# A change to a kernel

A Trainium2 kernel in raw Bass. Each change is traced through the code before it is run; then its result is given, and at the end why.

## The inputs

From the reference program:

~~~python
kernel_name = 'mk_xattn_ffn_d1_seqx_r4_ad5c67'
~~~

The reference program's inputs, by name, type and shape:

~~~text
x: float32 [16, 256, 256]
ctx_1024: float32 [16, 256, 256]
L0_xattn_Wq: float32 [256, 256]
L0_xattn_bq: float32 [256]
L0_xattn_Wk: float32 [256, 256]
L0_xattn_bk: float32 [256]
L0_xattn_Wv: float32 [256, 256]
L0_xattn_bv: float32 [256]
L0_xattn_Wo: float32 [256, 256]
L0_xattn_bo: float32 [256]
L0_ffn_clip_x: float32 [1]
L0_ffn_clip_down: float32 [1]
L0_ffn_w_gate: float32 [704, 256]
L0_ffn_w_up: float32 [704, 256]
L0_ffn_w_down: float32 [256, 704]
~~~

## The kernel

This version passes the check below. Parts that the changes do not touch are left out, as marked.

~~~python
from contextlib import ExitStack
import concourse.bass as bass
from concourse import mybir
FP32, BF16 = mybir.dt.float32, mybir.dt.bfloat16
ACT, ALU, AX = mybir.ActivationFunctionType, mybir.AluOpType, mybir.AxisListType
RMAX = bass.bass_isa.ReduceOp.max
P = 128
NB, N, C = 16, 256, 256
H, D = 16, 16
I = 704
IB = (I + P - 1) // P
IP = IB * P
I_LAST = I - (IB - 1) * P
KC = C // P
NT = N // P
W = NT * C
# ... lines 17 to 24 left out
QMAX = 127.0
MAGIC = 12582912.0
STEPS = NB + 4
LOOP_FROM, LOOP_TO = 4, NB - 2
class Batch:
    def __init__(self, i, off):
        self.i, self.off = i, off
        self.parity = off % 2
        self.active = i is not None or 0 <= off < NB
    def num(self, per, k=0):
        return per * self.off + k if self.i is None else self.i * (2 * per) + (per * self.off + k)
    def turn(self, per, k=0):
        return per * (self.off // 2) + k if self.i is None else self.i * per + (per * (self.off // 2) + k)
def wait(eng, sem, value):
    if isinstance(value, int) and value <= 0:
# ... lines 40 to 46 stand in the diff
        step(i, 1)
# ... lines 48 to 54 stand in the diff
        def sb(name, shape, dt):
            return es.enter_context(nc.sbuf_tensor(name, shape, dt))
        def sem(name):
            return es.enter_context(nc.semaphore(name))
# ... lines 59 to 74 left out
        v_sb = [carve(W) for _ in range(2)]
        x_sb = [tiles(carve(W)) for _ in range(2)]
        c_sb = [tiles(carve(W)) for _ in range(2)]
        xhat = tiles(carve(W))
        xT = tiles(carve(KC * N))
        cT = tiles(carve(KC * N))
        q_f, k_f = carve(KC * N), carve(KC * N)
        rest = carve(KC * N)
        q_p = carve(3 * KC * N // 2).bitcast(BF16).rearrange("p (r t) -> p r t", r=3)
        k_p = carve(3 * KC * N // 2).bitcast(BF16).rearrange("p (r t) -> p r t", r=3)
        oT = carve(4 * N).rearrange("p (g t) -> p g t", g=4)
        on = tiles(carve(W))
        attT = tiles(carve(KC * N))
        y_sb = tiles(carve(W))
        x2 = sb("x2", [P, NB * W], FP32)
# ... lines 90 to 92 left out
        def stage(words):
            a = yT[:, at[0]:at[0] + words]
            at[0] += words
            assert at[0] <= KC * TOK
            return a
# ... lines 98 to 108 stand in the diff
        diag = sb("diag", [P, KC, P], FP32)
        magic = sb("magic", [P, 1], FP32)
        minus_half = sb("minus_half", [P, NT], FP32)
        eps = sb("eps", [P, NT], FP32)
        zeros = sb("zeros", [P, NT, HALF], FP32)
        bq_c = sb("bq_c", [P, KC], FP32)
        bq4 = sb("bq4", [P, KC], FP32)
        bk_c = sb("bk_c", [P, KC], FP32)
        bv_r = sb("bv_r", [P, C], FP32)
        bo_r = sb("bo_r", [P, C], FP32)
        clips = sb("clips", [P, 2], FP32)
        clip_e = sb("clip_e", [P, 2], FP32)
        clip_s = sb("clip_s", [P, 2], FP32)
        w_max = sb("w_max", [P, 2 * IB + KC], FP32)
        w_scale = sb("w_scale", [P, 2 * IB + KC], FP32)
        w_inv = sb("w_inv", [P, 2 * IB + KC], FP32)
        d_row = sb("d_row", [P, C], FP32)
# ... lines 126 to 130 left out
        raw1 = sb("raw1", [P, NT, 6], FP32)
        mv1 = sb("mv1", [P, NT, 2], FP32)
        ve1 = sb("ve1", [P, NT], FP32)
        rstd1 = sb("rstd1", [P, NT], FP32)
        raw2 = sb("raw2", [P, NT, 6], FP32)
        mv2 = sb("mv2", [P, NT, 2], FP32)
        ve2 = sb("ve2", [P, NT], FP32)
        rstd2 = sb("rstd2", [P, NT], FP32)
        rec = sb("rec", [P, NT, H], FP32)
        y_max = sb("y_max", [P, NB], FP32)
# ... lines 141 to 155 left out
        bank = [es.enter_context(nc.psum_tensor(f"bank{n}", [P, 512], FP32)) for n in range(8)]
        S, ST, PV, M = bank[0:2], bank[2:4], bank[4:6], bank[6:8]
        q_dram = nc.dram_tensor("q_parts", [P, NB, 3, KC, N], BF16, kind="Internal").ap()
        k_dram = nc.dram_tensor("k_parts", [P, NB, 3, KC, N], BF16, kind="Internal").ap()
        x_v = x.rearrange("b (t p) c -> p b t c", p=P)
        c_v = ctxt.rearrange("b (t p) c -> p b t c", p=P)
        out_v = out.rearrange("b (t p) c -> p (b t) c", p=P)
# ... lines 163 to 171 stand in the diff
        xhat_done, xb_done = sem("xhat_done"), sem("xb_done")
        xT_done, xT_evac, cT_done, cT_evac = sem("xT_done"), sem("xT_evac"), sem("cT_done"), sem("cT_evac")
        q_done, q_evac, k_done, k_evac = sem("q_done"), sem("q_evac"), sem("k_done"), sem("k_evac")
        v_done, v_evac, vp_done = sem("v_done"), sem("v_evac"), sem("vp_done")
        q_part, q_split, k_part, k_split = sem("q_part"), sem("q_split"), sem("k_part"), sem("k_split")
        qk_written = sem("qk_written")
        stack_loaded = [[sem(f"stack_loaded{p}{n}") for n in range(2)] for p in range(2)]
        s_done, max_done = sem("s_done"), sem("max_done")
        m_hi, m_split, mT_done, m_evac = sem("m_hi"), sem("m_split"), sem("mT_done"), sem("m_evac")
        m_placed = [[sem(f"m_placed{p}{n}") for n in range(2)] for p in range(2)]
        st_done, exp_done, pv_done, oT_evac = sem("st_done"), sem("exp_done"), sem("pv_done"), sem("oT_evac")
        oTt_done, rec_done, on_done = sem("oTt_done"), sem("rec_done"), sem("on_done")
        att_done, att_evac, wo_done, x2_done = sem("att_done"), sem("att_evac"), sem("wo_done"), sem("x2_done")
        ln2_raw, ln2_mv, ln2_var, ln2_rstd = sem("ln2_raw"), sem("ln2_mv"), sem("ln2_var"), sem("ln2_rstd")
        y_done, y_maxed, yT_done, yT_evac = sem("y_done"), sem("y_maxed"), sem("yT_done"), sem("yT_evac")
# ... lines 187 to 189 left out
        ht_ready, hu_ready, hq_ready = sem("ht_ready"), sem("hu_ready"), sem("hq_ready")
        down_done, scaled_done, added_done = sem("down_done"), sem("scaled_done"), sem("added_done")
        out_written = [sem(f"out_written{n}") for n in range(2)]
# ... lines 193 to 195 left out
        def _(sp):
            for w, dst in zip(W_NAMES, nat):
                sp.dma_start(dst, w.rearrange("(m p) c -> p m c", p=P)).then_inc(attn_w_loaded, 16)
            def load_x(b):
                wait(sp, xhat_done, b.num(1, -1))
# ... lines 201 to 206 stand in the diff
            load_x(Batch(None, 0))
            sp.dma_start(bq_c[:, :], bq.rearrange("(m p) -> p m", p=P), allow_slow_non_contiguous=True).then_inc(consts_loaded, 16)
            sp.dma_start(bk_c[:, :], bk.rearrange("(m p) -> p m", p=P), allow_slow_non_contiguous=True).then_inc(consts_loaded, 16)
            sp.dma_start(bv_r[:, :], bv.partition_broadcast(P)).then_inc(consts_loaded, 16)
            sp.dma_start(bo_r[:, :], bo.partition_broadcast(P)).then_inc(consts_loaded, 16)
            sp.dma_start(clips[:, 0:1], clip_x.partition_broadcast(P)).then_inc(consts_loaded, 16)
            sp.dma_start(clips[:, 1:2], clip_down.partition_broadcast(P)).then_inc(consts_loaded, 16)
            for w, dst in ((w_gate, gu_nat[0]), (w_up, gu_nat[1])):
                full = (IB - 1) * P
                sp.dma_start(dst[:, 0:IB - 1, :], w[0:full, :].rearrange("(m p) c -> p m c", p=P)).then_inc(ffn_w_loaded, 16)
                sp.dma_start(dst[0:I_LAST, IB - 1, :], w[full:I, :]).then_inc(ffn_w_loaded, 16)
# ... lines 218 to 229 left out
            def place_max(b, half, loads_next=None):
                wait(sp, m_evac, b.num(2, half + 1))
                hs = slice(HALF * half, HALF * half + HALF)
                for part in range(2):
                    r = SPLIT_ROWS + part
                    if part and loads_next:
                        parts_written(loads_next)
                    sp.dma_start(QS[b.parity][r:r + 1, hs, :],
# ... lines 238 to 247 stand in the diff
                    parts_written(L)
                if L.active:
                    wait(sp, st_done, L.num(H, HALF - 2 * H))
                    load_stack(L, 0)
                if A.active:
                    wait(sp, q_split, A.num(1, 1))
# ... lines 254 to 276 left out
        def _(pool):
# ... lines 278 to 298 left out
            def rstd(b, mv_done, mv, ve, var_done, out_, last_use, done):
                wait(pool, mv_done, b.num(1, 1))
                pool.tensor_tensor(ve[:, :], mv[:, :, 1], eps[:, :], ALU.add).then_inc(var_done, 1)
                pool.wait_ge(var_done, b.num(1, 1))
                wait(pool, last_use, b.num(1))
                pool.tensor_tensor(out_[:, :], ve[:, :], minus_half[:, :], ALU.pow).then_inc(done, 1)
            def split3(b, evac, f, parts, part_done, split_done):
                pool.wait_ge(evac, b.num(1, 1))
                pool.tensor_tensor(rest, f, parts[:, 0, :], ALU.subtract)
                pool.tensor_tensor(parts[:, 1, :], f, parts[:, 0, :], ALU.subtract).then_inc(part_done, 1)
                pool.wait_ge(part_done, b.num(1, 1))
# ... lines 310 to 325 stand in the diff
                    for t in range(NT):
                        last = pool.tensor_tensor(VP[B.parity][:, t, :, 0:D],
                                                  v_sb[B.parity][:, t * C:t * C + C].rearrange("p (h d) -> p h d", h=H),
                                                  bv_r[:, :].rearrange("p (h d) -> p h d", h=H), ALU.add)
                    last.then_inc(vp_done, 1)
                if A.active:
# ... lines 332 to 337 stand in the diff
                    rstd(D_, ln2_mv, mv2, ve2, ln2_var, rstd2, y_done, ln2_rstd)
            run_steps(pool, step)
            for n in range(2):
                pool.wait_ge(col_ready, n + 1)
# ... lines 342 to 351 left out
        def _(act):
            def evac_weights(w):
                act.wait_ge(wt_transposed, w + 1)
                nc.scalar.activation(WT[:, w, :, :].rearrange("p k c -> p (k c)"), bank[w][:, :], ACT.Copy)\
                    .then_inc(wt_copied, 1)
            for w in range(4):
                evac_weights(w)
            act.wait_ge(consts_loaded, 96)
# ... lines 360 to 370 stand in the diff
                wait(act, oTt_done, b.num(2))
                nc.scalar.activation(oT[:, 2 * half:2 * half + 2, :].rearrange("p g t -> p (g t)"), PV[half][:, :], ACT.Copy)\
                    .then_inc(oT_evac, 1)
            def evac_qk(b, done, src, dst, parts, last_use, scale, bias, evac):
                act.wait_ge(done, b.num(1, 1))
                wait(act, last_use, b.num(1))
                wait(act, qk_written, b.num(32))
                for to in (dst, parts[:, 0, :]):
                    for m in range(KC):
                        last = nc.scalar.activation(to[:, m * N:m * N + N], src[:, m * N:m * N + N], ACT.Identity,
# ... lines 381 to 412 stand in the diff
            def quant_y(c):
                wait(act, yu_ready, c.num(1))
                nc.scalar.activation(y_t[:, :].rearrange("p (k t) -> p k t", k=KC), yT_v[:, :, bass.ds(c.num(CH), CH)],
                                     ACT.Identity, scale=a_inv[0][:, :], bias=magic[:, :]).then_inc(yt_ready, 1)
            def gate_chunk(i, u, more):
# ... lines 418 to 420 left out
                for b in range(IB):
# ... lines 422 to 424 left out
                    nc.scalar.activation(silu[n % 2], bank[2 * (n % 4)][:, :], ACT.Silu,
                                         scale=gu_scale[:, b:b + 1]).then_inc(silu_done, 1)
# ... lines 427 to 437 left out
            def quant_h(i, u):
                c = Batch(i, u)
                wait(act, hu_ready, c.num(1))
                nc.scalar.activation(h_t.rearrange("p (b t) -> p b t", b=IB), h_all[:, :, bass.ds(c.num(CH), CH)],
                                     ACT.Identity, scale=a_inv[1][:, :], bias=magic[:, :]).then_inc(ht_ready, 1)
# ... lines 443 to 448 left out
        def _(dve):
            own = [0]
            def own_step(ins):
# ... lines 452 to 506 stand in the diff
                last.then_inc(raw_done, 1)
            def aggregate(raw, mv, mv_done):
                for t in range(NT):
                    last = nc.vector.bn_aggr(mv[:, t, :], raw[:, t, :])
                last.then_inc(mv_done, 1)
            def normalise(dst, src, mv, rs):
                for t in range(NT):
                    last = nc.vector.tensor_scalar(dst[:, t, :], src[:, t, :], mv[:, t, 0:1], rs[:, t:t + 1],
# ... lines 515 to 532 stand in the diff
                            wait(dve, m_split, B.num(2, -2))
                        dve.wait_ge(s_done, B.num(H, h + 1))
# ... lines 535 to 584 stand in the diff
                dve.wait_ge(all_reduced, n + 1)
                own_step(nc.vector.tensor_scalar(a_scale[n][:, :], g_max[n][:, :], clip_s[:, n:n + 1], 1.0 / QMAX,
                                                 ALU.mult, ALU.mult))
            dve.wait_ge(y_maxed, NB)
            activation_scale(0, y_max[:, :])
            nc.vector.tensor_scalar(gu_scale[:, :], w_scale[:, 0:2 * IB], a_scale[0][:, :], None, ALU.mult)
            nc.vector.reciprocal(a_inv[0][:, :], a_scale[0][:, :]).then_inc(scale_ready, 1)
# ... lines 592 to 657 left out
        def _(pe):
            pe.wait_ge(idents_ready, 2)
            pe.wait_ge(attn_w_loaded, 64)
            for w in range(4):
                for m in range(KC):
                    for k in range(KC):
# ... lines 664 to 711 stand in the diff
                if g % 2 == 0:
                    wait(pe, oT_evac, b.num(2, half - 1))
                if g == 0:
                    pe.wait_ge(vp_done, b.num(1, 1))
                pe.wait_ge(exp_done, b.num(H, 4 * g + 4))
                for t in range(NT):
                    for j in range(4):
                        h = 4 * g + j
                        last = nc.tensor.matmul(PV[half][32 * j:32 * j + 32, (g % 2) * N:(g % 2) * N + N],
                                                VP[b.parity][:, t, h, :], PT[h % PT_RING][:, t * N:t * N + N],
                                                start=(t == 0), stop=(t == NT - 1), skip_group_check=True)
# ... lines 723 to 734 stand in the diff
                            pe.wait_ge(stack_loaded[B.parity][h // HALF], B.turn(192, 192))
                        wait(pe, max_done, B.num(H, h - 1))
                        q, k = QS[B.parity], KS[B.parity]
                        for t in range(NT):
# ... lines 739 to 741 left out
                    if C_.active:
                        if h % HALF == 0:
                            pe.wait_ge(m_placed[C_.parity][h // HALF], C_.turn(32, 32))
                        wait(pe, exp_done, C_.num(H, h - 1))
                        q, k = QS[C_.parity], KS[C_.parity]
                        for t in range(NT):
# ... lines 748 to 818 stand in the diff
                c = Batch(i, u)
                pe.wait_ge(yq_ready, c.num(1, 1))
                for b in range(IB):
# ... lines 822 to 868 left out
~~~

## The check

Each version is built for the chip and then run in the instruction-level simulator with its race detector on. The run must end, and the outputs must be finite and agree with the reference within bounds. A version can fail by a data race, a semaphore race, a deadlock, NaN or inf, wrong values, a read of memory that it has not written, or a refusal by the build. The simulator fills memory that was never written with NaN and refuses most reads of bytes that still belong to an earlier tile. The race detector takes semaphore waits and drains, with what follows from them, as order. Queue order serves between TensorE's matmuls and transposes, except in the row-tile case below; on another engine it does not order a compute instruction's write after an earlier compute instruction's read, whatever the distance. It also counts as data races, when nothing orders them, two engines on one PSUM bank and 32-partition quadrant, reads included; two matmuls from different row tiles of one tiling mode into one bank and quadrant; and two Pool instructions in which different Q7 cores both read or both write the same 16 partitions, the cores being counted from each operand's start partition. A wait on an engine's compute instruction covers its earlier compute instructions. Most reads of SBUF or PSUM bytes last written under another tensor's name are refused, padding included.

## Change 1, to the kernel above

~~~diff
--- before.py
+++ after.py
@@ -40,7 +40,7 @@
         return
     eng.wait_ge(sem, value)
 def run_steps(eng, step):
-    for s in range(LOOP_FROM):
+    for s in range(-1, LOOP_FROM):
         step(None, s)
     with eng.Fori(LOOP_FROM // 2, LOOP_TO // 2) as i:
         step(i, 0)
@@ -48,7 +48,7 @@
     for s in range(LOOP_TO, STEPS):
         step(None, s)
 def stages(i, s):
-    return [Batch(i, s - lag) for lag in range(5)]
+    return [Batch(i, s - lag) for lag in range(-1, 5)]
 def build(nc, x, ctxt, wq, bq, wk, bk, wv, bv, wo, bo, clip_x, clip_down, w_gate, w_up, w_down, out):
     es = ExitStack()
     with es:
@@ -98,11 +98,13 @@
         nat = [stage(KC * C).rearrange("p (m c) -> p m c", m=KC) for _ in range(4)]
         gu_nat = [stage(IB * C).rearrange("p (m c) -> p m c", m=IB) for _ in range(2)]
         d_nat = stage(KC * IP).rearrange("p (m c) -> p m c", m=KC)
-        quant = stage(IB * C)
+        spare = NB * W - 2 * IB * C - 3 * IB * C // 2
+        quant = [x2[:, spare + n * IB * C:spare + (n + 1) * IB * C] for n in range(2)] + [stage(IB * C)]
+        spare += 2 * IB * C
+        n_int = [x2[:, spare + n * IB * C // 2:spare + (n + 1) * IB * C // 2].bitcast(BF16) for n in range(3)]
         WT = sb("WT", [P, 4, KC, C], FP32)
         gu_int = [sb(f"gu_int{n}", [P, KC, IP], BF16) for n in range(2)]
         d_int = sb("d_int", [P, IB, C], BF16)
-        n_int = sb("n_int", [P, IB * C], BF16)
         ident = sb("ident", [P, P], FP32)
         ident16 = sb("ident16", [P, P], BF16)
         ones = sb("ones", [P, P], FP32)
@@ -163,9 +165,10 @@
         attn_w_loaded, ffn_w_loaded, consts_loaded = sem("attn_w_loaded"), sem("ffn_w_loaded"), sem("consts_loaded")
         zeroed, idents_ready, clip_exp = sem("zeroed"), sem("idents_ready"), sem("clip_exp")
         vec_step = sem("vec_step")
+        w_inv_ready, w_rounded = sem("w_inv_ready"), sem("w_rounded")
         int_ready, int_transposed, int_copied = sem("int_ready"), sem("int_transposed"), sem("int_copied")
         wt_transposed, wt_copied = sem("wt_transposed"), sem("wt_copied")
-        diag_ready, d_row_done, setup_done, bq_ready = sem("diag_ready"), sem("d_row_done"), sem("setup_done"), sem("bq_ready")
+        diag_ready, d_row_done, bq_ready = sem("diag_ready"), sem("d_row_done"), sem("bq_ready")
         x_loaded = [sem(f"x_loaded{n}") for n in range(2)]
         c_loaded = [sem(f"c_loaded{n}") for n in range(2)]
         ln1_raw, ln1_mv, ln1_var, ln1_rstd = sem("ln1_raw"), sem("ln1_mv"), sem("ln1_var"), sem("ln1_rstd")
@@ -201,6 +204,7 @@
                 wait(sp, xb_done, b.num(1, -1))
                 sp.dma_start(x_sb[b.parity], x_v[:, bass.ds(b.num(1), 1), :, :].rearrange("p o t c -> p (o t) c"))\
                     .then_inc(x_loaded[b.parity], 16)
+            def load_c(b):
                 wait(sp, cT_done, b.num(1, -1))
                 sp.dma_start(c_sb[b.parity], c_v[:, bass.ds(b.num(1), 1), :, :].rearrange("p o t c -> p (o t) c"))\
                     .then_inc(c_loaded[b.parity], 16)
@@ -238,10 +242,12 @@
                                  m_row[b.parity][half][HALF * part:HALF * part + HALF, :])\
                         .then_inc(m_placed[b.parity][half], 16)
             def step(i, s):
-                A, L, B, C_, _ = stages(i, s)
-                ahead = Batch(i, s + 1)
+                N_, A, L, B, C_, _ = stages(i, s)
+                ahead = Batch(i, s + 2)
                 if ahead.active:
                     load_x(ahead)
+                if N_.active:
+                    load_c(N_)
                 if C_.active:
                     place_max(C_, 1, L if L.active else None)
                 elif L.active:
@@ -310,16 +316,9 @@
                 pool.tensor_tensor(parts[:, 2, :], rest, parts[:, 1, :], ALU.subtract).then_inc(split_done, 1)
                 pool.wait_ge(split_done, b.num(1, 1))
             def step(i, s):
-                A, L, B, C_, D_ = stages(i, s)
+                N_, A, L, B, C_, D_ = stages(i, s)
                 if C_.active:
                     split_max(C_, 1)
-                if A.active:
-                    rstd(A, ln1_mv, mv1, ve1, ln1_var, rstd1, xhat_done, ln1_rstd)
-                    pool.wait_ge(x_loaded[A.parity], A.turn(16, 16))
-                    if i is None and s == 0:
-                        pool.wait_ge(consts_loaded, 96)
-                    pool.tensor_tensor(x2[:, bass.ds(A.num(W), W)].rearrange("p (t c) -> p t c", t=NT), x_sb[A.parity],
-                                       bo_r[:, :].unsqueeze(1).broadcast_to([P, NT, C]), ALU.add).then_inc(xb_done, 1)
                 if B.active:
                     pool.wait_ge(v_evac, B.num(1, 1))
                     wait(pool, pv_done, B.num(4, -4))
@@ -332,6 +331,13 @@
                     split3(A, q_evac, q_f, q_p, q_part, q_split)
                 if B.active:
                     split_max(B, 0)
+                if N_.active:
+                    if i is None and s == -1:
+                        pool.wait_ge(consts_loaded, 96)
+                    pool.wait_ge(x_loaded[N_.parity], N_.turn(16, 16))
+                    pool.tensor_tensor(x2[:, bass.ds(N_.num(W), W)].rearrange("p (t c) -> p t c", t=NT), x_sb[N_.parity],
+                                       bo_r[:, :].unsqueeze(1).broadcast_to([P, NT, C]), ALU.add).then_inc(xb_done, 1)
+                    rstd(N_, ln1_mv, mv1, ve1, ln1_var, rstd1, xhat_done, ln1_rstd)
                 if A.active:
                     split3(A, k_evac, k_f, k_p, k_part, k_split)
                 if D_.active:
@@ -360,11 +366,30 @@
             nc.scalar.activation(clip_e[:, :], clips[:, :], ACT.Exp, scale=-1.0).then_inc(clip_exp, 1)
             nc.scalar.activation(bq4[:, :], bq_c[:, :], ACT.Copy, scale=0.25).then_inc(bq_ready, 1)
             act.wait_ge(bq_ready, 1)
-            act.wait_ge(setup_done, 1)
+            def round_weights(n):
+                blocks = IB if n < 2 else KC
+                src = gu_nat[n] if n < 2 else d_nat
+                dst = quant[n].rearrange("p (m c) -> p m c", m=blocks)
+                act.wait_ge(w_inv_ready, n + 1)
+                for b in range(blocks):
+                    k = n * IB + b
+                    last = nc.scalar.activation(dst[:, b, :], src[:, b, :], ACT.Identity, scale=w_inv[:, k:k + 1],
+                                                bias=magic[:, :])
+                last.then_inc(w_rounded, 1)
+            def evac_ints():
+                act.wait_ge(int_transposed, 1)
+                for n in range(2):
+                    for k in range(KC):
+                        nc.scalar.activation(gu_int[n][:, k, :], bank[2 * n + k][:, :].bitcast(BF16)[:, 0:IP], ACT.Copy)
+                for k in range(2):
+                    nc.scalar.activation(d_int[:, 3 * k:3 * k + 3, :].rearrange("p b c -> p (b c)"),
+                                         bank[4 + k][:, :].bitcast(BF16)[:, 0:3 * C], ACT.Copy)
+                act.wait_ge(d_row_done, 1)
+                nc.scalar.activation(d_row[:, :], M[0][:, 0:C], ACT.Copy).then_inc(int_copied, 1)
             def evac_max(b, half):
                 act.wait_ge(mT_done, b.num(2, half + 1))
                 wait(act, m_placed[b.parity][half], b.turn(32))
-                src = M[0][:, :].bitcast(BF16)
+                src = M[1][:, :].bitcast(BF16)
                 nc.scalar.activation(m_row[b.parity][half][:, :], src[0:H, 0:N], ACT.Copy).then_inc(m_evac, 1)
             def evac_o(b, half):
                 act.wait_ge(pv_done, b.num(4, 2 * half + 2))
@@ -381,32 +406,41 @@
                                                     scale=scale, bias=bias[:, m:m + 1])
                 last.then_inc(evac, 1)
             def step(i, s):
-                A, L, B, C_, D_ = stages(i, s)
+                N_, A, L, B, C_, D_ = stages(i, s)
                 for h in range(H):
                     if C_.active:
                         act.wait_ge(st_done, C_.num(H, h + 1))
                         wait(act, pv_done, C_.num(4, h // 4 - 1))
                         nc.scalar.activation(PT[h % PT_RING], ST[h % 2][:, :], ACT.Exp).then_inc(exp_done, 1)
-                    if h == 1 and C_.active:
-                        evac_max(C_, 1)
+                    if h == 0 and A.active:
+                        act.wait_ge(cT_done, A.num(1, 1))
+                        wait(act, v_done, A.num(1))
+                        nc.scalar.activation(cT.rearrange("p k t -> p (k t)"), M[1][:, :], ACT.Copy).then_inc(cT_evac, 1)
                     if h == 2 and D_.active:
                         evac_o(D_, 1)
-                    if h == 6 and A.active:
-                        evac_qk(A, q_done, M[1], q_f, q_p, q_split, 0.25, bq4, q_evac)
+                    if h == 3 and C_.active:
+                        evac_max(C_, 1)
+                    if h == 5 and A.active:
+                        evac_qk(A, q_done, M[0], q_f, q_p, q_split, 0.25, bq4, q_evac)
+                    if h == 8 and A.active:
+                        evac_qk(A, k_done, M[0], k_f, k_p, k_split, 1.0, bk_c, k_evac)
                     if h == 7 and D_.active:
                         act.wait_ge(att_done, D_.num(1, 1))
                         wait(act, wo_done, D_.num(1))
-                        nc.scalar.activation(attT.rearrange("p k t -> p (k t)"), M[0][:, :], ACT.Copy).then_inc(att_evac, 1)
-                    if h == 8 and A.active:
-                        evac_qk(A, k_done, M[1], k_f, k_p, k_split, 1.0, bk_c, k_evac)
+                        nc.scalar.activation(attT.rearrange("p k t -> p (k t)"), M[1][:, :], ACT.Copy).then_inc(att_evac, 1)
                     if h == 10 and C_.active:
                         evac_o(C_, 0)
-                    if h == 11 and B.active:
+                    if h == 14 and B.active:
                         evac_max(B, 0)
-                    if h == 14 and D_.active:
+                    if h == 15 and D_.active:
                         act.wait_ge(yT_done, D_.num(1, 1))
                         nc.scalar.activation(yT_v[:, :, bass.ds(D_.num(N), N)],
                                              M[1][:, :].rearrange("p (k t) -> p k t", k=KC), ACT.Copy).then_inc(yT_evac, 1)
+                if i is None and s == 0:
+                    for n in range(3):
+                        round_weights(n)
+                if i is None and s == 1:
+                    evac_ints()
             run_steps(act, step)
             act.wait_ge(scale_ready, 1)
             act.wait_ge(yT_evac, NB)
@@ -452,55 +486,35 @@
                 own[0] += 1
                 ins.then_inc(vec_step, 1)
                 dve.wait_ge(vec_step, own[0])
-            dve.wait_ge(ffn_w_loaded, 80)
-            dve.wait_ge(idents_ready, 2)
             nc.vector.memset(gu_nat[0][I_LAST:, IB - 1, :], 0.0)
             nc.vector.memset(gu_nat[1][I_LAST:, IB - 1, :], 0.0)
             nc.vector.memset(d_nat[:, :, I:IP], 0.0)
             for p in range(2):
                 nc.vector.memset(KS[p][SPLIT_ROWS:, :, :], 1.0)
-            nc.vector.memset(w_max[:, :], 1.0)
-            own_step(nc.vector.memset(n_int[:, :], 0.0))
-            rows = [(n, b, P if b < IB - 1 else I_LAST) for n in range(2) for b in range(IB)]
-            for n, b, r in rows:
-                nc.vector.tensor_reduce(w_max[0:r, n * IB + b:n * IB + b + 1], gu_nat[n][0:r, b, :], AX.X, ALU.max,
-                                        apply_absolute_value=True)
-            for m in range(KC):
-                last = nc.vector.tensor_reduce(w_max[:, 2 * IB + m:2 * IB + m + 1], d_nat[:, m, 0:I], AX.X, ALU.max,
-                                               apply_absolute_value=True)
-            own_step(last)
-            own_step(nc.vector.tensor_scalar(w_scale[:, :], w_max[:, :], 1.0 / QMAX, None, ALU.mult))
-            own_step(nc.vector.reciprocal(w_inv[:, :], w_scale[:, :]))
-            for n in range(3):
-                nat_n = gu_nat[n] if n < 2 else d_nat
-                blocks = IB if n < 2 else KC
-                width = C if n < 2 else IP
-                q3 = quant.rearrange("p (m c) -> p m c", m=blocks)
-                for b in range(blocks):
-                    k = n * IB + b
-                    last = nc.vector.tensor_scalar(q3[:, b, :], nat_n[:, b, :], w_inv[:, k:k + 1], QMAX, ALU.mult, ALU.min)
+            own_step(nc.vector.memset(y_max[:, :], 0.0))
+            def weight_scales():
+                dve.wait_ge(ffn_w_loaded, 80)
+                for n in range(2):
+                    nc.vector.tensor_reduce(w_max[:, n * IB:n * IB + IB], gu_nat[n], AX.X, ALU.max,
+                                            apply_absolute_value=True)
+                own_step(nc.vector.tensor_reduce(w_max[:, 2 * IB:2 * IB + KC], d_nat, AX.X, ALU.max,
+                                                 apply_absolute_value=True))
+                for n in range(2):
+                    last = nc.vector.memset(w_max[I_LAST:, n * IB + IB - 1:n * IB + IB], QMAX)
                 own_step(last)
-                own_step(nc.vector.tensor_scalar(quant, quant, -QMAX - 1.0, MAGIC, ALU.max, ALU.add))
-                wait(dve, int_transposed, n)
-                nc.vector.tensor_scalar(n_int[:, :], quant, MAGIC, None, ALU.subtract).then_inc(int_ready, 1)
-                dve.wait_ge(int_transposed, n + 1)
-                if n < 2:
-                    for k in range(KC):
-                        last = nc.vector.tensor_copy(gu_int[n][:, k, :], bank[4 + 2 * n + k][:, :].bitcast(BF16)[:, 0:IP])
-                else:
-                    for k in range(2):
-                        last = nc.vector.tensor_copy(d_int[:, 3 * k:3 * k + 3, :].rearrange("p b c -> p (b c)"),
-                                                     bank[4 + k][:, :].bitcast(BF16)[:, 0:3 * C])
-                last.then_inc(int_copied, 1)
-            for m in range(KC):
-                last = nc.vector.tensor_scalar(diag[:, m, :], ident[:, :], w_scale[:, 2 * IB + m:2 * IB + m + 1], None, ALU.mult)
-            last.then_inc(diag_ready, 1)
-            dve.wait_ge(d_row_done, 1)
-            nc.vector.tensor_copy(d_row[:, :], bank[6][:, 0:C])
-            dve.wait_ge(clip_exp, 1)
-            own_step(nc.vector.tensor_scalar(clip_e[:, :], clip_e[:, :], 1.0, None, ALU.add))
-            nc.vector.reciprocal(clip_s[:, :], clip_e[:, :]).then_inc(setup_done, 1)
-            own_step(nc.vector.memset(y_max[:, :], 0.0))
+                own_step(nc.vector.tensor_scalar(w_scale[:, :], w_max[:, :], 1.0 / QMAX, None, ALU.mult))
+                nc.vector.reciprocal(w_inv[:, :], w_scale[:, :]).then_inc(w_inv_ready, 3)
+                for m in range(KC):
+                    last = nc.vector.tensor_scalar(diag[:, m, :], ident[:, :], w_scale[:, 2 * IB + m:2 * IB + m + 1], None,
+                                                   ALU.mult)
+                last.then_inc(diag_ready, 1)
+                dve.wait_ge(clip_exp, 1)
+                own_step(nc.vector.tensor_scalar(clip_e[:, :], clip_e[:, :], 1.0, None, ALU.add))
+                own_step(nc.vector.reciprocal(clip_s[:, :], clip_e[:, :]))
+            def weight_ints():
+                for n in range(3):
+                    dve.wait_ge(w_rounded, n + 1)
+                    nc.vector.tensor_scalar(n_int[n], quant[n], MAGIC, QMAX, ALU.subtract, ALU.min).then_inc(int_ready, 1)
             def stats(src, raw, raw_done):
                 for t in range(NT):
                     last = nc.vector.bn_stats(raw[:, t, :], src[:, t, :])
@@ -515,18 +529,18 @@
                                                    ALU.subtract, ALU.mult)
                 return last
             def step(i, s):
-                A, L, B, C_, D_ = stages(i, s)
+                N_, A, L, B, C_, D_ = stages(i, s)
                 if D_.active:
                     x2_b = x2[:, bass.ds(D_.num(W), W)]
                     x2_t = x2_b.rearrange("p (t c) -> p t c", t=NT)
                 for h in range(H):
-                    if h == 0 and A.active:
-                        dve.wait_ge(x_loaded[A.parity], A.turn(16, 16))
-                    if h == 1 and A.active:
-                        dve.wait_ge(ln1_raw, A.num(1, 1))
-                    if h == 11 and D_.active:
+                    if h == 8 and N_.active:
+                        dve.wait_ge(x_loaded[N_.parity], N_.turn(16, 16))
+                    if h == 9 and N_.active:
+                        dve.wait_ge(ln1_raw, N_.num(1, 1))
+                    if h == 12 and D_.active:
                         dve.wait_ge(x2_done, D_.num(1, 1))
-                    if h == 12 and D_.active:
+                    if h == 13 and D_.active:
                         dve.wait_ge(ln2_raw, D_.num(1, 1))
                     if B.active:
                         if h == 0:
@@ -535,50 +549,52 @@
                         nc.vector.tensor_reduce(m_neg[B.parity][:, :, h], S[h % 2][:, :].rearrange("p (t k) -> p t k", t=NT),
                                                 AX.X, ALU.max, negate=True).then_inc(max_done, 1)
                     if h == 0 and A.active:
-                        stats(x_sb[A.parity], raw1, ln1_raw)
-                    if h == 1 and A.active:
-                        aggregate(raw1, mv1, ln1_mv)
-                    if h == 2 and A.active:
-                        dve.wait_ge(ln1_rstd, A.num(1, 1))
-                        wait(dve, xT_done, A.num(1))
-                        normalise(xhat, x_sb[A.parity], mv1, rstd1).then_inc(xhat_done, 1)
-                    if h == 2 and A.active:
                         dve.wait_ge(xT_done, A.num(1, 1))
                         wait(dve, q_done, A.num(1))
-                        nc.vector.tensor_copy(xT.rearrange("p k t -> p (k t)"), M[1][:, :]).then_inc(xT_evac, 1)
-                    if h in (3, 4) and D_.active:
-                        t = h - 3
-                        ps = M[t % 2][:, :].rearrange("p (h e) -> p h e", h=H)
+                        nc.vector.tensor_copy(xT.rearrange("p k t -> p (k t)"), M[0][:, :]).then_inc(xT_evac, 1)
+                    if h in (4, 6) and D_.active:
+                        t = h // 6
+                        ps = M[1][:, :].rearrange("p (h e) -> p h e", h=H)
                         dve.wait_ge(oTt_done, D_.num(2, t + 1))
                         nc.vector.reciprocal(rec[:, t, :], ps[:, :, D]).then_inc(rec_done, 1)
                         dve.wait_ge(rec_done, D_.num(2, t + 1))
                         wait(dve, att_done, D_.num(1))
                         nc.vector.tensor_tensor(on[:, t, :].rearrange("p (h d) -> p h d", h=H), ps[:, :, 0:D],
-                                                rec[:, t, :].unsqueeze(2).broadcast_to([P, H, D]), ALU.mult).then_inc(on_done, 1)
-                    if h == 5 and A.active:
-                        dve.wait_ge(cT_done, A.num(1, 1))
-                        wait(dve, v_done, A.num(1))
-                        nc.vector.tensor_copy(cT.rearrange("p k t -> p (k t)"), M[0][:, :]).then_inc(cT_evac, 1)
-                    if h == 9 and D_.active:
+                                                rec[:, t, :].unsqueeze(2).broadcast_to([P, H, D]), ALU.mult)\
+                            .then_inc(on_done, 1)
+                    if h == 8 and N_.active:
+                        stats(x_sb[N_.parity], raw1, ln1_raw)
+                    if h == 9 and N_.active:
+                        aggregate(raw1, mv1, ln1_mv)
+                    if h == 11 and D_.active:
                         dve.wait_ge(wo_done, D_.num(1, 1))
                         dve.wait_ge(xb_done, D_.num(1, 1))
-                        nc.vector.tensor_tensor(x2_b, M[0][:, :], x2_b, ALU.add).then_inc(x2_done, 1)
-                    if h == 10 and A.active:
+                        nc.vector.tensor_tensor(x2_b, M[1][:, :], x2_b, ALU.add).then_inc(x2_done, 1)
+                    if h == 12 and D_.active:
+                        stats(x2_t, raw2, ln2_raw)
+                    if h == 13 and D_.active:
+                        aggregate(raw2, mv2, ln2_mv)
+                    if h == 13 and N_.active:
+                        dve.wait_ge(ln1_rstd, N_.num(1, 1))
+                        wait(dve, xT_done, N_.num(1))
+                        normalise(xhat, x_sb[N_.parity], mv1, rstd1).then_inc(xhat_done, 1)
+                    if h == 14 and D_.active:
+                        dve.wait_ge(ln2_rstd, D_.num(1, 1))
+                        wait(dve, yT_done, D_.num(1))
+                        wait(dve, y_maxed, D_.num(1))
+                        normalise(y_sb, x2_t, mv2, rstd2).then_inc(y_done, 1)
+                    if h == 15 and A.active:
                         dve.wait_ge(v_done, A.num(1, 1))
                         wait(dve, vp_done, A.num(1, -1))
-                        nc.vector.tensor_copy(v_sb[A.parity], M[1][:, :]).then_inc(v_evac, 1)
-                    if h == 11 and D_.active:
-                        stats(x2_t, raw2, ln2_raw)
-                    if h == 12 and D_.active:
-                        aggregate(raw2, mv2, ln2_mv)
-                    if h == 13 and D_.active:
-                        dve.wait_ge(ln2_rstd, D_.num(1, 1))
-                        wait(dve, yT_done, D_.num(1))
-                        normalise(y_sb, x2_t, mv2, rstd2).then_inc(y_done, 1)
-                    if h == 14 and D_.active:
+                        nc.vector.tensor_copy(v_sb[A.parity], M[0][:, :]).then_inc(v_evac, 1)
+                    if h == 15 and D_.active:
                         dve.wait_ge(y_done, D_.num(1, 1))
                         nc.vector.tensor_reduce(y_max[:, bass.ds(D_.num(1), 1)], y_sb.rearrange("p t c -> p (t c)"), AX.X,
                                                 ALU.max, apply_absolute_value=True).then_inc(y_maxed, 1)
+                if i is None and s == -1:
+                    weight_scales()
+                if i is None and s == 0:
+                    weight_ints()
             run_steps(dve, step)
             def activation_scale(n, col_src):
                 nc.vector.tensor_reduce(g_col[n][:, :], col_src, AX.X, ALU.max).then_inc(col_ready, 1)
@@ -664,48 +680,43 @@
                         last = nc.tensor.transpose(bank[w][:, k * C + m * P:k * C + m * P + P], nat[w][:, m, k * P:k * P + P],
                                                    ident[:, :])
                 last.then_inc(wt_transposed, 1)
-            for n in range(3):
-                pe.wait_ge(int_ready, n + 1)
-                if n < 2:
-                    src = n_int[:, :].rearrange("p (m c) -> p m c", m=IB)
+            pe.wait_ge(wt_copied, 4)
+            pe.wait_ge(idents_ready, 4)
+            def transpose_ints():
+                pe.wait_ge(int_ready, 3)
+                for n in range(2):
+                    src = n_int[n].rearrange("p (m c) -> p m c", m=IB)
                     for k in range(KC):
-                        dst = bank[4 + 2 * n + k][:, :].bitcast(BF16)
+                        dst = bank[2 * n + k][:, :].bitcast(BF16)
                         for b in range(IB):
-                            last = nc.tensor.transpose(dst[:, b * P:b * P + P], src[:, b, k * P:k * P + P], ident16[:, :])
-                else:
-                    pe.wait_ge(int_copied, 2)
-                    src = n_int[:, :].rearrange("p (m c) -> p m c", m=KC)
-                    for b in range(IB):
-                        dst = bank[4 + b // 3][:, :].bitcast(BF16)
-                        for m in range(KC):
-                            o = (b % 3) * C + m * P
-                            last = nc.tensor.transpose(dst[:, o:o + P], src[:, m, b * P:b * P + P], ident16[:, :])
+                            nc.tensor.transpose(dst[:, b * P:b * P + P], src[:, b, k * P:k * P + P], ident16[:, :])
+                src = n_int[2].rearrange("p (m c) -> p m c", m=KC)
+                for b in range(IB):
+                    dst = bank[4 + b // 3][:, :].bitcast(BF16)
+                    for m in range(KC):
+                        o = (b % 3) * C + m * P
+                        last = nc.tensor.transpose(dst[:, o:o + P], src[:, m, b * P:b * P + P], ident16[:, :])
                 last.then_inc(int_transposed, 1)
-            pe.wait_ge(diag_ready, 1)
-            for m in range(KC):
-                last = nc.tensor.matmul(bank[6][:, m * P:m * P + P], ones[:, :], diag[:, m, :], start=True, stop=True)
-            last.then_inc(d_row_done, 1)
-            pe.wait_ge(wt_copied, 4)
-            pe.wait_ge(setup_done, 1)
-            pe.wait_ge(int_copied, 3)
-            pe.wait_ge(idents_ready, 4)
+                pe.wait_ge(diag_ready, 1)
+                pe.wait_ge(v_evac, 2)
+                for m in range(KC):
+                    last = nc.tensor.matmul(M[0][:, m * P:m * P + P], ones[:, :], diag[:, m, :], start=True, stop=True)
+                last.then_inc(d_row_done, 1)
             def transposes(dst, src):
                 for t in range(NT):
                     for k in range(KC):
                         last = nc.tensor.transpose(dst[:, k * N + t * P:k * N + t * P + P], src[:, t, k * P:k * P + P],
                                                    ident[:, :])
                 return last
-            def project(dst, w, src):
-                for m in range(KC):
-                    for k in range(KC):
-                        last = nc.tensor.matmul(dst[:, m * N:m * N + N], WT[:, w, k, m * P:m * P + P], src[:, k, :],
-                                                start=(k == 0), stop=(k == KC - 1))
+            def project(dst, w, src, m):
+                for k in range(KC):
+                    last = nc.tensor.matmul(dst[:, m * N:m * N + N], WT[:, w, k, m * P:m * P + P], src[:, k, :],
+                                            start=(k == 0), stop=(k == KC - 1))
                 return last
-            def project_tokens(dst, w, src):
-                for t in range(NT):
-                    for k in range(KC):
-                        last = nc.tensor.matmul(dst[:, t * C:t * C + C], src[:, k, t * P:t * P + P], WT[:, w, k, :],
-                                                start=(k == 0), stop=(k == KC - 1))
+            def project_tokens(dst, w, src, t):
+                for k in range(KC):
+                    last = nc.tensor.matmul(dst[:, t * C:t * C + C], src[:, k, t * P:t * P + P], WT[:, w, k, :],
+                                            start=(k == 0), stop=(k == KC - 1))
                 return last
             def pv_group(b, g):
                 half = g // 2
@@ -723,12 +734,12 @@
                 last.then_inc(pv_done, 1)
             def transpose_max(b, half):
                 pe.wait_ge(m_split, b.num(2, half + 1))
-                dst = M[0][:, :].bitcast(BF16)
+                dst = M[1][:, :].bitcast(BF16)
                 for t in range(NT):
                     last = nc.tensor.transpose(dst[0:H, t * P:t * P + P], m_hl[half][:, t, :], ident16[:, :])
                 last.then_inc(mT_done, 1)
             def step(i, s):
-                A, L, B, C_, D_ = stages(i, s)
+                N_, A, L, B, C_, D_ = stages(i, s)
                 for h in range(H):
                     if B.active:
                         if h % HALF == 0:
@@ -748,71 +759,78 @@
                             last = nc.tensor.matmul(ST[h % 2][:, t * N:t * N + N], k[0:SCORE_ROWS, h, t * P:t * P + P],
                                                     q[0:SCORE_ROWS, h, :], start=True, stop=True)
                         last.then_inc(st_done, 1)
-                    if h == 1 and C_.active:
-                        wait(pe, m_evac, C_.num(2, 1))
-                        transpose_max(C_, 1)
-                    if h == 2 and A.active:
+                    if h == 0 and A.active:
                         pe.wait_ge(xhat_done, A.num(1, 1))
                         wait(pe, v_evac, A.num(1))
+                        transposes(M[0], xhat).then_inc(xT_done, 1)
+                        pe.wait_ge(c_loaded[A.parity], A.turn(16, 16))
+                        wait(pe, cT_evac, A.num(1))
                         wait(pe, yT_evac, A.num(1, -4))
-                        transposes(M[1], xhat).then_inc(xT_done, 1)
-                    if h in (3, 4) and D_.active:
-                        t = h - 3
+                        if C_.active:
+                            wait(pe, m_evac, C_.num(2, 1))
+                        transposes(M[1], c_sb[A.parity]).then_inc(cT_done, 1)
+                    if h == 1 and D_.active:
+                        pv_group(D_, 3)
+                    if h == 2 and C_.active:
+                        if A.active:
+                            pe.wait_ge(cT_evac, A.num(1, 1))
+                        wait(pe, m_evac, C_.num(2, 1))
+                        wait(pe, yT_evac, C_.num(1, -1))
+                        transpose_max(C_, 1)
+                    if h in (2, 4) and A.active:
+                        pe.wait_ge(xT_evac, A.num(1, 1))
+                        last = project(M[0], 0, xT, h // 4)
+                        if h == 4:
+                            last.then_inc(q_done, 1)
+                    if h in (3, 5) and D_.active:
+                        t = h // 5
                         if t == 0:
                             pe.wait_ge(oT_evac, D_.num(2, 2))
                             if C_.active:
                                 pe.wait_ge(m_evac, C_.num(2, 2))
-                            wait(pe, x2_done, D_.num(1))
+                            wait(pe, yT_evac, D_.num(1))
                         else:
-                            if A.active:
-                                pe.wait_ge(xT_evac, A.num(1, 1))
-                            wait(pe, yT_evac, D_.num(1))
+                            pe.wait_ge(on_done, D_.num(2, 1))
                         for g in range(4):
-                            last = nc.tensor.transpose(M[t % 2][:, g * P:g * P + P], oT[:, g, t * P:t * P + P], ident[:, :])
+                            last = nc.tensor.transpose(M[1][:, g * P:g * P + P], oT[:, g, t * P:t * P + P], ident[:, :])
                         last.then_inc(oTt_done, 1)
-                    if h == 5 and A.active:
-                        pe.wait_ge(c_loaded[A.parity], A.turn(16, 16))
-                        wait(pe, cT_evac, A.num(1))
-                        if C_.active:
-                            pe.wait_ge(m_evac, C_.num(2, 2))
-                        if D_.active:
-                            pe.wait_ge(on_done, D_.num(2, 1))
-                        transposes(M[0], c_sb[A.parity]).then_inc(cT_done, 1)
-                    if h == 6 and A.active:
-                        pe.wait_ge(xT_evac, A.num(1, 1))
-                        if D_.active:
-                            pe.wait_ge(on_done, D_.num(2, 2))
-                        project(M[1], 0, xT).then_inc(q_done, 1)
                     if h == 7 and D_.active:
                         pe.wait_ge(on_done, D_.num(2, 2))
+                        transposes(M[1], on).then_inc(att_done, 1)
+                    if h in (6, 7) and A.active:
+                        if h == 6:
+                            pe.wait_ge(q_evac, A.num(1, 1))
+                            pe.wait_ge(cT_evac, A.num(1, 1))
+                        last = project(M[0], 1, cT, h - 6)
+                        if h == 7:
+                            last.then_inc(k_done, 1)
+                    if h in (8, 10) and D_.active:
+                        pe.wait_ge(att_evac, D_.num(1, 1))
+                        last = project_tokens(M[1], 3, attT, h // 10)
+                        if h == 10:
+                            last.then_inc(wo_done, 1)
+                    if h in (5, 9, 13) and C_.active:
+                        pv_group(C_, h // 4 - 1)
+                    if h in (12, 14) and A.active:
+                        pe.wait_ge(k_evac, A.num(1, 1))
+                        last = project_tokens(M[0], 2, cT, h // 14)
+                        if h == 14:
+                            last.then_inc(v_done, 1)
+                    if h == 13 and B.active:
+                        if D_.active:
+                            pe.wait_ge(x2_done, D_.num(1, 1))
                         if A.active:
                             pe.wait_ge(cT_evac, A.num(1, 1))
-                        transposes(M[0], on).then_inc(att_done, 1)
-                    if h == 8 and A.active:
-                        pe.wait_ge(cT_evac, A.num(1, 1))
-                        pe.wait_ge(q_evac, A.num(1, 1))
-                        project(M[1], 1, cT).then_inc(k_done, 1)
-                    if h == 9 and D_.active:
-                        pe.wait_ge(att_evac, D_.num(1, 1))
-                        project_tokens(M[0], 3, attT).then_inc(wo_done, 1)
-                    if h == 10 and A.active:
-                        pe.wait_ge(k_evac, A.num(1, 1))
-                        project_tokens(M[1], 2, cT).then_inc(v_done, 1)
-                    if h == 11 and B.active:
-                        if D_.active:
-                            pe.wait_ge(x2_done, D_.num(1, 1))
-                        elif A.active:
-                            pe.wait_ge(cT_evac, A.num(1, 1))
+                        wait(pe, m_evac, B.num(2))
                         transpose_max(B, 0)
-                    if h == 14 and D_.active:
+                    if h == 15 and D_.active:
                         pe.wait_ge(y_done, D_.num(1, 1))
-                        if A.active:
-                            pe.wait_ge(v_evac, A.num(1, 1))
+                        if B.active:
+                            pe.wait_ge(m_evac, B.num(2, 1))
                         transposes(M[1], y_sb).then_inc(yT_done, 1)
-                    if h == 1 and D_.active:
-                        pv_group(D_, 3)
-                    if h in (5, 9, 13) and C_.active:
-                        pv_group(C_, h // 4 - 1)
+                if i is None and s == 1:
+                    transpose_ints()
+                    pe.wait_ge(int_copied, 1)
             run_steps(pe, step)
             pe.wait_ge(yT_evac, NB)
             def gate_chunk(i, u):
~~~

### Trace

1. Hunks in order.
 - `run_steps`, `stages`: a step -1 and a stage `N_` one batch ahead of `A`.
 - Staging: `quant[0..1]` and `n_int[0..2]` go into the tail of `x2`; `quant[2]` stays in the `yT` stage.
 - Semaphores: `w_inv_ready` and `w_rounded` new, `setup_done` gone.
 - SP: `load_c` split from `load_x`, which now runs two batches ahead.
 - Pool: the `x2` bias add and LN1 `rstd` move to `N_`.
 - ACT: `round_weights`, `evac_ints`, the cT evacuation; M[0]/M[1] roles swapped.
 - DVE: weight preparation becomes `weight_scales`/`weight_ints`; slots move.
 - PE: `transpose_ints`; projections split in two; M[0] for A, M[1] for C/D/B.

2. Indices. Lags are -1..4. Step -1 has only `N_`=0; step 4 has N_=5, A=4, L=3, B=2, C=1, D=0; step 19 has D=15. The loop covers steps 4..13, and its last `ahead` is batch 15. At step 14 `ahead` is 16, inactive. Slot arithmetic: `h // 4` gives 0,1 for (2,4); `h // 5` for (3,5); `h // 6` for (4,6); `h // 10` for (8,10); `h // 14` for (12,14). All correct.

3. Does the tail of `x2` meet a live batch? W=512, NB*W=8192, IB*C=1536. `spare`=8192-3072-2304=2816. quant[0] 2816..4352, quant[1] 4352..5888, n_int 5888, 6656, 7424, ending at 8192. Batch 5 owns 2560..3072 and is first written by Pool in step 4. Rounding (ACT step 0), subtraction (DVE step 0) and transposes (PE step 1) precede: Pool in step 3 waits `q_evac` for batch 3, which follows PE's `q_done`, issued after `pe.wait_ge(int_copied, 1)`. All bytes carry the name x2 and are written before being read. Closed.

4. Are scales right with padding? I_LAST=64. The DVE memsets zero partitions 64..127 of the last block and columns 704..767 of `d_nat`, disjoint from the DMAs. The reduces read after `ffn_w_loaded` 80 and an `own_step`. Padding rows give 0, then become QMAX behind another `own_step`, so the scale is 1 and no reciprocal of zero arises. Rounding is one multiply-add into MAGIC; subtraction and `min` QMAX keep the range.

5. The DVE wait on `idents_ready` is removed, yet `diag` reads `ident`. Before `weight_scales`, DVE at h=13 of step -1 waits `ln1_rstd` for batch 0, a Pool increment later than Pool's set-up. If Pool writes `ident` (the writer is left out), this covers it; PE's `idents_ready` 4 covers PE. `magic` likewise reaches ACT through `w_inv_ready`.

6. `w_inv_ready` rises by 3 in one compute increment and ACT waits for 1, 2, 3. The Trainium skill's quick reference says compute semaphores increment by 1. Whether a 3 is refused is not settled by the printed lines. As arithmetic, one increment meets all three waits, so no semaphore race follows.

7. Integer banks. In step 1 only N_=2, A=1, L=0 are active; S, ST and PV are unused, and the set-up transposes left banks 0..3 before `wt_copied` 4. PE fills 0..3 and 4,5, then M[0] after `v_evac` 2, which is batch 1's V evacuation. ACT copies all and increments `int_copied`; PE waits for it before step 2 writes S or M[0]. No cycle: ACT needs only PE, PE needs DVE's step 1 h=15, which needs PE h=14.

8. M[0] in a middle step: xT needs `v_evac` ≥ A; q needs `xT_evac`; k needs `q_evac`; v needs `k_evac`; DVE empties at h=15. Each half-projection closes its own group, so a later `start` clears bits but loses no sum, as the PSUM page of the Trainium skill describes.

9. M[1]: cT waits `cT_evac` ≥ A, `yT_evac` ≥ A-4 (the previous step's D) and `m_evac` ≥ 2C+1. The max transpose of C waits `cT_evac`; in steps 16..18, with A gone, `yT_evac` ≥ C-1 is exactly the previous D. oT pass 0 waits `m_evac` 2C+2, pass 1 waits `on_done` 2D+1, att waits 2D+2, wo waits `att_evac`, B's max waits `x2_done` and `m_evac` ≥ 2B, and yT waits `m_evac` 2B+1. At steps 18 and 19 B is inactive, but `y_done` implies `x2_done`. Every change of user is guarded, so no bank conflict appears.

10. Same-engine reuse. `raw1`: aggregation is followed by DVE's `ln1_rstd` wait, covering it through Pool. `mv1`: the next step's `xT_done` wait implies normalise has finished. `rstd1` waits `xhat_done`. `y_sb` waits `yT_done` and the added `y_maxed`. `rec` is covered through `wo_done`. `xT` and `cT` wait `q_done` and `v_done`.

11. Loads. `load_x(b)` waits both `xhat_done` and `xb_done` at b-1, so batch b-2 in that slot has been used; `stats` precedes normalise. `load_c(b)` waits `cT_done` b-1, whose last reader is PE. First trips: x0 loads before the loop; x1 and c0 load in step -1.

12. Is there a cycle in the new slot order? ACT h=0 needs PE h=0. PE h=3's oT pass needs ACT h=2 and h=3, but ST h=3 is issued before it, so exp 3 runs. PE h=5 needs DVE h=4; PE h=6 needs ACT h=5; PE h=8 needs ACT h=7; PE h=13 needs DVE h=11 and Pool's B maximum after h=7. DVE h=13 needs Pool's `N_` part, which follows that maximum and needs DVE h=9. DVE h=14 needs Pool after `k_evac`, ACT h=8. PE h=15 needs DVE h=14 and ACT h=14. All point backwards. The middle SP lines are left out; the printed later `m_evac` at h=14 only feeds the next step's h=0.

13. Forecast: the riskiest new access is the weight scratch in `x2`, closed by `int_copied` ahead of Pool's batch 5 add. The remaining doubts are the increment of 3 and the unseen SP lines. No fault follows from the printed code, so a pass is expected.

Verdict before the run: it passes the check (chance of passing: 77 in 100).

### Result

The version passed the check.

## Why change 1 passed

A near version failed with a data race:

~~~text
PsumBankConflict: PSUM bank conflict (core 0): Activation READ(bank0) and the earlier PE WRITE(bank0) both use PSUM bank 0, partitions 0-31, and nothing orders them: the earlier instruction is PE instruction #96 and engine Activation is only synchronized with PE instructions through #92.
Prior Instruction I-3304 :  PE Matmult out=[dt.float32@bank0_set+256:[[512, 128], [1, 256]]] in=[dt.bfloat16@arena_set+8192:[[49152, 96], [1, 256]], dt.bfloat16@arena_set+128:[[49152, 96], [1, 128]]] start_tensor_calc=True stop_tensor_calc=True tile_size=(128, 128) tile_position=(0, 0)  update:S[s_done]++1
[cut]
~~~

From that version to this one:

~~~diff
--- before.py
+++ after.py
@@ -763,6 +763,4 @@
                         pe.wait_ge(xhat_done, A.num(1, 1))
                         wait(pe, v_evac, A.num(1))
-                        if i is None and s == 2:
-                            pe.wait_ge(int_copied, 1)
                         transposes(M[0], xhat).then_inc(xT_done, 1)
                         pe.wait_ge(c_loaded[A.parity], A.turn(16, 16))
@@ -833,4 +831,5 @@
                 if i is None and s == 1:
                     transpose_ints()
+                    pe.wait_ge(int_copied, 1)
             run_steps(pe, step)
             pe.wait_ge(yT_evac, NB)
~~~

The easiest place to break is the one-off integer pass. `transpose_ints()` runs on PE at the end of step 1 and fills `bank[2 * n + k]` (banks 0 to 3), `bank[4 + b // 3]` (banks 4 and 5) and `M[0]`. ACT empties them in `evac_ints()` at the end of its own step 1. Banks 0 and 1 are also `S`, and in step 2 batch 0 becomes `B`, so PE's h=0 body begins with score matmuls into `S[h % 2]`, bank 0.

The line that keeps this right is `pe.wait_ge(int_copied, 1)` directly after `transpose_ints()`, before any step 2 instruction. `int_copied` is incremented by the last ACT copy, so it covers the earlier ones.

The near version had the same wait in step 2, but in the `h == 0 and A.active` block, ahead of `transposes(M[0], xhat)`. That guards `M[0]` but stands after the B block. The message shows the result: a PE matmul updating `s_done` writes bank 0, an Activation instruction reads bank 0, and nothing orders them. The read is likely the first copy in `evac_ints`, since the message does not print it.

The deciding rule, two engines on one PSUM bank and quadrant without order, comes from the message and the PSUM skill page. On a chip the near version could also spoil the weights (not run).

The trace in hindsight. The forecast was right. Step 7 decided it: it places `int_copied` "before step 2 writes S or M[0]", and the near version shows that the S half is what matters. Step 13 names a different access as the riskiest, but credits the same wait.

Two clauses are too broad, without harm to the verdict. Step 1 gives M[1] to C, D and B, but A's `transposes(M[1], c_sb[A.parity])` uses it too, as step 9 says. Step 12 ends by saying that the `m_evac` of h=14 only feeds the next step's h=0, but PE at h=15 of the same step waits for it, as the same step says earlier.

Steps 5 and 12 rested partly on left-out lines: the writers of `ident` and `magic`, and the middle of SP's `step`. The pass settles those, and the increment doubt of step 6, for this build and simulator only.

To carry over. When one-off set-up work borrows PSUM banks inside a pipelined loop, check that the wait for its evacuation precedes the first later writer of every borrowed bank in issue order, not just the writer it stands beside.
